# A change to a kernel

A Trainium2 kernel in Tile for eight cores. Each change is traced through the code before it is run; then its result is given, and at the end why.

## The inputs

From the reference program:

~~~python
kernel_name = 'mk_adaln_d1_jaxref_r8_d9799a'
~~~

The reference program's inputs, by name, type and shape, before any split over the cores:

~~~text
L0_attn_x: bfloat16 [8, 512, 128]
L0_attn_Wq: bfloat16 [128, 1024]
L0_attn_Wk: bfloat16 [128, 1024]
L0_attn_Wv: bfloat16 [128, 1024]
L0_attn_Wo: bfloat16 [1024, 128]
L0_attn_rel_emb: bfloat16 [32, 16]
L0_ffn_gate_w: bfloat16 [2, 128]
L0_ffn_w1: bfloat16 [2, 128, 512]
L0_ffn_b1: bfloat16 [2, 512]
L0_ffn_w2: bfloat16 [2, 512, 128]
L0_ffn_b2: bfloat16 [2, 128]
L0_ffn_sw1: bfloat16 [128, 512]
L0_ffn_sb1: bfloat16 [512]
L0_ffn_sw2: bfloat16 [512, 128]
L0_ffn_sb2: bfloat16 [128]
L0_c: bfloat16 [8, 128]
L0_wmod: bfloat16 [128, 768]
~~~

## The kernel

This version passes the check below.

~~~python
import numpy as np
import ml_dtypes
from concourse import mybir
import concourse.bass as bass
from concourse.kernels.custom_comms.mesh import tile_mesh_allgather_device
BF = mybir.dt.bfloat16
HF = mybir.dt.float16
F32 = mybir.dt.float32
AF = mybir.ActivationFunctionType
ALU = mybir.AluOpType
AX = mybir.AxisListType
BUCKET_STARTS = [0, 1, 2, 3, 4, 5, 6, 7, 8, 12, 16, 23, 32, 46, 64, 91]
ALPHA = 3.5
POOL_STEPS = (0, 1, 3, 5, 9, 11, 13)
SHARED_STEPS = (10, 12, 14, 15)
def input_shard_spec():
    b = ("core_a", "core_b", "hbm")
    return {"L0_attn_x": (b, None, None), "L0_c": (b, None)}
def _bucket(d):
    n = -d
    base = 16 if n < 0 else 0
    n = abs(n)
    return base + sum(1 for s in BUCKET_STARTS[1:] if n >= s)
def kernel(tc, ins, outs):
    nc = tc.nc
    x_d, c_d = ins["L0_attn_x"], ins["L0_c"]
    out_d = outs[0]
    groups = [list(range(8))]
    E = mybir.EngineType
    oh = np.zeros((32, 512 + 128), np.float32)
    for i in range(511):
        oh[_bucket(255 - i), i] += 1.0
        oh[15, i] -= 1.0
    oh[31, 512:] += 1.0
    oh[15, 512:] -= 1.0
    oh_d = nc.inline_tensor(oh.astype(ml_dtypes.bfloat16), name="oh_tab")
    eye = np.eye(128, dtype=np.float32)
    rev = np.kron(np.eye(2), np.eye(64)[::-1])
    idh_d = nc.inline_tensor(np.concatenate([eye, rev], 1).astype(np.float16), name="idh_tab")
    idb_d = nc.inline_tensor(eye.astype(ml_dtypes.bfloat16), name="idb_tab")
    with tc.sbuf_pool(name="const", bufs=1) as cp, tc.sbuf_pool(name="work", bufs=2) as wp, \
            tc.psum_pool(name="ps", bufs=1) as ps, tc.manual_schedule(engines={E.PE, E.Activation, E.DVE, E.Pool, E.SP}):
        def mm(out, lhsT, rhs, start, stop, **kw):
            return nc.tensor.matmul(out, lhsT, rhs, start=start, stop=stop, **kw)
        def misc(shape, dtype=F32):
            return ps.tile(shape, dtype, name="m", tag="m", bufs=4)
        def big(shape=(128, 1024), dtype=F32):
            return ps.tile(list(shape), dtype, name="S", tag="S", bufs=2, offset=0)
        def bank(i):
            return ps.tile([128, 2, 256], F32, name=f"B{i}", tag=f"B{i}", bufs=1, offset=2048 * (i ^ 2))
        x = cp.tile([128, 2, 2, 128], BF, name="x")
        ccol = cp.tile([128, 1], BF, name="ccol")
        idhr = cp.tile([128, 256], HF, name="idhr")
        idh = idhr[:, 0:128]
        wmod = cp.tile([128, 6, 128], BF, name="wmod")
        wk = cp.tile([128, 1024], BF, name="wk")
        wq = cp.tile([128, 1024], BF, name="wq")
        wv = cp.tile([128, 1024], BF, name="wv")
        idb = cp.tile([128, 128], BF, name="idb")
        rel = cp.tile([32, 16], BF, name="rel")
        oht = cp.tile([32, 640], BF, name="oht")
        rows = cp.tile([14, 128], BF, name="rows")
        nc.sync.dma_start(out=x[:], in_=x_d[0].rearrange("(h p b) d -> p h b d", p=128, b=2))
        nc.sync.dma_start(out=ccol[:], in_=c_d.rearrange("o d -> d o"))
        nc.gpsimd.dma_start(out=rel[:], in_=ins["L0_attn_rel_emb"][:, :])
        nc.gpsimd.dma_start(out=oht[:], in_=oh_d[:, :])
        wmod_d = ins["L0_wmod"].rearrange("k (s d) -> k s d", s=6)
        nc.sync.dma_start(out=wmod[:, 0:2, :], in_=wmod_d[:, 0:2, :])
        nc.sync.dma_start(out=idhr[:], in_=idh_d[:, :])
        nc.sync.dma_start(out=wk[:], in_=ins["L0_attn_Wk"][:, :])
        nc.sync.dma_start(out=wq[:], in_=ins["L0_attn_Wq"][:, :])
        nc.sync.dma_start(out=wv[:], in_=ins["L0_attn_Wv"][:, :])
        b1z = cp.tile([128, 1536], BF, name="b1z")
        wsrc = cp.tile([128, 512], BF, name="wsrc")
        nc.vector.memset(wsrc[:], 0.0)
        epsc = cp.tile([128, 1], F32, name="epsc")
        nc.vector.memset(epsc[:], 1e-5)
        nc.scalar.preload_act_table_set("natural_log_exp_and_others")
        ones = cp.tile([128, 128], BF, name="ones")
        nc.gpsimd.memset(ones[:], 1.0)
        v = cp.tile([128, 4, 16, 65], HF, name="v")
        nc.gpsimd.memset(v[:, :, :, 64:65], 1.0)
        nc.gpsimd.memset(b1z[:], 0.0)
        ones2 = cp.tile([128, 256], BF, name="ones2")
        nc.gpsimd.memset(ones2[:], 1.0)
        wps_ = [big()]
        def warm(n, w=512):
            for _ in range(n):
                mm(wps_[0][:, 0:w], wsrc[:, 0:128], wsrc[:, 0:w], True, True)
        def ln_stats(blocks, tag):
            n = len(blocks)
            st = wp.tile([128, n, 6], F32, name="st" + tag)
            mv = wp.tile([128, n, 2], F32, name="mv" + tag)
            for i, b in enumerate(blocks):
                nc.vector.bn_stats(st[:, i, :], b)
            for i, b in enumerate(blocks):
                nc.vector.bn_aggr(mv[:, i, :], st[:, i, :])
            return mv
        def ln_rstd(mv, n, tag):
            lv = wp.tile([128, n, 1], F32, name="lv" + tag)
            nc.scalar.activation(lv[:], mv[:, :, 1:2], AF.Ln, bias=epsc[:])
            rs = wp.tile([128, n, 1], F32, name="rs" + tag)
            nc.scalar.activation(rs[:], lv[:], AF.Exp, scale=-0.5)
            return rs
        en = cp.tile([128, 1], F32, name="en")
        sg = cp.tile([128, 1], F32, name="sg")
        shl = cp.tile([128, 2], BF, name="shl")
        xn = cp.tile([128, 4, 128], HF, name="xn")
        modc = cp.tile([128, 2], F32, name="modc")
        modd = cp.tile([128, 2], F32, name="modd")
        ca1, sa, cb1, sb = (t[:, j:j + 1] for t in (modc, modd) for j in range(2))
        hT = cp.tile([128, 512], HF, name="hT")
        def xnorm(eng, h, b, mv, rs):
            eng.tensor_scalar(xn[:, 2 * h + b, :], x[:, h, b, :], mv[:, b, 0:1], rs[:, b, :], ALU.subtract, ALU.mult)
        hTr = cp.tile([128, 512], HF, name="hTr")
        hp_ = {}
        def hperm(h, rev):
            t = misc([128, 2, 128])
            hp_[h, rev] = t[:]
            for b in range(2):
                mm(t[:, b ^ rev, 0:128], xn[:, 2 * h + b, :], idhr[:, rev * 128:rev * 128 + 128], True, True)
        def hmod(h, rev):
            dst = (hTr if rev else hT)[:, h * 256:(h + 1) * 256].rearrange("k (p b) -> k b p", b=2)
            if rev and not h:
                nc.scalar.activation(dst, hp_[h, rev], AF.Identity, bias=sa, scale=ca1)
            else:
                nc.vector.tensor_scalar(dst, hp_[h, rev], ca1, sa, ALU.mult, ALU.add)
        sq = cp.tile([128, 2, 8, 8], BF, name="sq")
        def samples(i):
            w = (wk, wq)[i]
            nc.scalar.activation(sq[:, i], w[:].rearrange("k (p s f) -> k p s f", p=8, f=16)[:, :, :, 0], AF.Abs)
        def modulation(t_p, sc, sh):
            for j, sl in enumerate((sc, sh)):
                for i in range(2):
                    mm(t_p[:, j:j + 1], wmod[:, sl, :], shl[:, i:i + 1], i == 0, i == 1)
        def modulation_copy(t, t_p):
            nc.vector.tensor_scalar(t[:, 0:1], t_p[:, 0:1], 1.0, None, ALU.add)
            nc.vector.tensor_copy(t[:, 1:2], t_p[:, 1:2])
        K = {}
        warm(6)
        modc_p = misc([128, 18])
        L_p = misc([16, 512])
        EL = cp.tile([16, 512], BF, name="EL")
        ed = cp.tile([128, 16, 1], F32, name="ed")
        st = cp.tile([128, 4, 6], F32, name="st")
        mv = [cp.tile([128, 2, 2], F32, name=f"mv{h}") for h in range(2)]
        lv = [cp.tile([128, 2, 1], F32, name=f"lv{h}") for h in range(2)]
        rs = [cp.tile([128, 2, 1], F32, name=f"rs{h}") for h in range(2)]
        def rstd1(h, k):
            if k == 0:
                nc.scalar.activation(lv[h][:], mv[h][:, :, 1:2], AF.Ln, bias=epsc[:])
            else:
                nc.scalar.activation(rs[h][:], lv[h][:], AF.Exp, scale=-0.5)
        nc.scalar.activation(en[:], ccol[:], AF.Exp, scale=-1.0)
        for b in range(2):
            nc.vector.bn_stats(st[:, b, :], x[:, 0, b, :])
        nc.vector.tensor_scalar(en[:], en[:], 1.0, None, ALU.add)
        for b in range(2):
            nc.vector.bn_aggr(mv[0][:, b, :], st[:, b, :])
        nc.vector.reciprocal(sg[:], en[:])
        rstd1(0, 0)
        rstd1(0, 1)
        nc.vector.tensor_tensor(shl[:, 0:1], sg[:], ccol[:], ALU.mult)
        nc.vector.scalar_tensor_tensor(shl[:, 1:2], ccol[:], sg[:], shl[:, 0:1], ALU.mult, ALU.subtract)
        mm(L_p[:, 0:511], rel[:], oht[:, 0:511], True, True)
        mm(modc_p[:, 2:18], oht[:, 512:640], rel[:], True, True)
        nc.scalar.activation(EL[:, 0:511], L_p[:, 0:511], AF.Exp)
        xnorm(nc.vector, 0, 0, mv[0], rs[0])
        xnorm(nc.vector, 0, 1, mv[0], rs[0])
        modulation(modc_p, 1, 0)
        warm(1, 256)
        hperm(0, 1)
        hperm(0, 0)
        modulation_copy(modc, modc_p)
        warm(1)
        for b in range(2):
            nc.vector.bn_stats(st[:, 2 + b, :], x[:, 1, b, :])
        hmod(0, 1)
        hmod(0, 0)
        for b in range(2):
            nc.vector.bn_aggr(mv[1][:, b, :], st[:, 2 + b, :])
        samples(0)
        samples(1)
        nc.scalar.activation(ed[:, :, 0], modc_p[:, 2:18], AF.Exp)
        rstd1(1, 0)
        L_dram = nc.dram_tensor("L_dram", [16, 512], BF)
        E_dram = nc.dram_tensor("E_dram", [16, 512], BF)
        TE = [cp.tile([128, 2, 346], BF, name=f"TE{p}") for p in range(8)]
        def load_T(p, src):
            nc.sync.dma_start(out=TE[p][:], in_=bass.AP(src, 2 * p * 512, [[1, 128], [512, 2], [1, 346]]))
        wo = cp.tile([128, 8, 128], BF, name="wo")
        w1 = cp.tile([128, 3, 512], BF, name="w1")
        w2 = cp.tile([128, 12, 128], BF, name="w2")
        b2 = cp.tile([1, 3, 128], BF, name="b2")
        QT = [[None, None] for _ in range(8)]
        KT = [None] * 8
        def proj_k(p, halves=None, pool=misc):
            if KT[p] is None:
                KT[p] = cp.tile([128, 512], HF, name=f"KT{p}")
            for c in (halves or [slice(0, 512)]):
                t = pool([128, 512])
                mm(t[:, c], wk[:, p * 128:(p + 1) * 128], hTr[:, c], True, True)
                nc.vector.tensor_copy(KT[p][:, c], t[:, c])
        def proj_q(p, hf, copy=None, pool=misc):
            t = pool([128, 256])
            mm(t[:], wq[:, p * 128:(p + 1) * 128], hT[:, hf * 256:hf * 256 + 256], True, True)
            QT[p][hf] = cp.tile([128, 256], HF, name=f"QT{p}_{hf}")
            (copy or nc.vector.tensor_copy)(QT[p][hf][:], t[:])
        def proj_v(b, i, copy=None):
            t = misc([128, 512])
            mm(t[:], hTr[:, b * 128:(b + 1) * 128], wv[:, i * 512:(i + 1) * 512], True, True)
            (copy or nc.vector.tensor_copy)(v[:, b, i * 8:(i + 1) * 8, 0:64], t[:].rearrange("k (h d) -> k h d", d=64))
        vp = cp.tile([128, 2, 16, 65], HF, name="vp")
        R = cp.tile([128, 2, 8, 4], F32, name="R")
        nshift = cp.tile([128, 8], F32, name="nshift")
        BAND = [{}, {}]
        for hf in range(2):
            for kb in range(4):
                lo = max(hf * 256, (kb - 1) * 128)
                hi = min(hf * 256 + 256, kb * 128 + 218)
                if hi > lo:
                    BAND[hf][kb] = (lo - hf * 256, lo - kb * 128 + 128, hi - lo)
        ctxn = [cp.tile([128, 2, 1024], HF, name=f"ctxn{h}") for h in range(2)]
        NS = 16
        St, Pt = {}, {}
        def scores(s, j):
            hf, p = divmod(s, 8)
            S = St[s, j] = big()
            for i in range(2):
                kb = 2 * j + i
                for h in range(2):
                    r = slice(64 * h, 64 * h + 64)
                    mm(S[:, h * 512 + i * 256:h * 512 + i * 256 + 256], KT[p][r, kb * 128:(kb + 1) * 128], QT[p][hf][r, :],
                       i == 0, False, tile_position=(64 * h, 0), skip_group_check=True)
        def expo(s, j):
            P = Pt[s, j] = wp.tile([128, 2, 2, 256], BF, name="P", tag="P", bufs=12)
            nc.scalar.activation(P[:].rearrange("k a b q -> k (a b q)"), St.pop((s, j))[:], AF.Exp, bias=nshift[:, s % 8:s % 8 + 1])
        def mult(s, j):
            hf, p = divmod(s, 8)
            for i in range(2):
                if 2 * j + i in BAND[hf]:
                    q0, t0, w = BAND[hf][2 * j + i]
                    eng = nc.gpsimd if s in POOL_STEPS or (s in SHARED_STEPS and 2 * j + i == 3) else nc.vector
                    band = Pt[s, j][:, :, i, q0:q0 + w]
                    eng.tensor_tensor(band, band, TE[p][:, :, t0:t0 + w], ALU.mult)
        def ctx_sum(s, C, kbs, first):
            hf, p = divmod(s, 8)
            for n, kb in enumerate(kbs):
                for qb in range(2):
                    for h in range(2):
                        vt = vp[:, kb - 2] if (kb > 2 * hf + qb + 1) else v[:, kb]
                        mm(C[:, qb * 2 + h, :], Pt[s, kb // 2][:, h, kb % 2, qb * 128:(qb + 1) * 128], vt[:, 2 * p + h, :],
                           first and n == 0 and qb == 0 and h == 0, not first and n == 1, skip_group_check=True)
        def ctx(s):
            hf, p = divmod(s, 8)
            C = misc([128, 4, 65])
            for qb in range(2):
                for h in range(2):
                    for kb in range(4):
                        vt = vp[:, kb - 2] if (kb > 2 * hf + qb + 1) else v[:, kb]
                        mm(C[:, qb * 2 + h, :], Pt[s, kb // 2][:, h, kb % 2, qb * 128:(qb + 1) * 128], vt[:, 2 * p + h, :],
                           kb == 0, kb == 3)
            ctx_norm(s, C)
        def ctx_norm(s, C):
            hf, p = divmod(s, 8)
            del Pt[s, 0], Pt[s, 1]
            nc.vector.reciprocal(R[:, hf, p, :], C[:, :, 64])
            nc.vector.tensor_tensor(
                ctxn[hf][:, :, p * 128:(p + 1) * 128].rearrange("k q (h d) -> k q h d", h=2),
                C[:, :, 0:64].rearrange("k (q h) d -> k q h d", q=2),
                R[:, hf, p, :].rearrange("k (q h o) -> k q h o", q=2, o=1).to_broadcast([128, 2, 2, 64]), ALU.mult)
        late = {}
        def late_a():
            m_p = misc([128, 4])
            modulation(m_p[:, 0:2], 4, 3)
            modulation(m_p[:, 2:4], 2, 5)
            mg = late["m"] = cp.tile([128, 4], F32, name="mg")
            nc.vector.tensor_copy(mg[:], m_p[:])
            rT_p = misc([128, 14], BF)
            nc.tensor.transpose(rT_p[:], rows[:], idb[0:14, 0:14])
            rT = K["rT"] = cp.tile([128, 14], F32, name="rT")
            nc.vector.tensor_copy(rT[:], rT_p[:])
        lo, g = cp.tile([128, 2], F32, name="lo"), cp.tile([128, 2], F32, name="g")
        gh = cp.tile([128, 2, 2], BF, name="gh")
        late_dve = [
            lambda: nc.vector.tensor_scalar(lo[:], late["m"][:, 2:4], -0.25, None, ALU.min),
            lambda: nc.vector.scalar_tensor_tensor(g[:], late["m"][:, 2:4], 0.25, lo[:], ALU.max, ALU.subtract),
            lambda: nc.vector.scalar_tensor_tensor(g[:], late["m"][:, 2:4], 0.0, g[:], ALU.is_ge, ALU.mult),
            lambda: nc.vector.tensor_tensor(g[:], g[:], lo[:], ALU.add),
            lambda: nc.vector.tensor_copy(gh[:, 0, :], g[:]),
            lambda: nc.vector.tensor_tensor(gh[:, 1, :], g[:], gh[:, 0, :], ALU.subtract),
            lambda: modulation_copy(modd, late["m"][:, 0:2]),
        ]
        def late_g():
            gr = K["gr"] = cp.tile([128, 4, 128], BF, name="gr")
            nc.gpsimd.tensor_copy(gr[:], gh[:].rearrange("k t s -> k (t s)").unsqueeze(2).to_broadcast([128, 4, 128]))
        def late_h():
            rT = K["rT"]
            ng = cp.tile([128, 1], F32, name="ng")
            g0r = K["g0r"] = cp.tile([128, 2, 128], BF, name="g0r")
            nc.gpsimd.tensor_copy(g0r[:, 0, :], rT[:, 12:13].to_broadcast([128, 128]))
            nc.gpsimd.tensor_scalar(ng[:], rT[:, 13:14], -1.0, None, ALU.mult)
            nc.gpsimd.tensor_copy(g0r[:, 1, :], ng[:].to_broadcast([128, 128]))
        def late_b():
            g_p = misc([128, 2, 128])
            for s in range(2):
                for t in range(2):
                    mm(g_p[:, s, :], K["gr"][:, 2 * t + s, :], idb[:], t == 0, t == 1)
            ga = K["ga"] = cp.tile([128, 256], F32, name="ga")
            nc.vector.tensor_copy(ga[:], g_p[:].rearrange("k a d -> k (a d)"))
        def late_c():
            ga = K["ga"]
            wos = K["wos"] = cp.tile([128, 8, 128], BF, name="wos")
            nc.gpsimd.tensor_tensor(wos[:], wo[:], ga[:, 0:128].unsqueeze(1).to_broadcast([128, 8, 128]), ALU.mult)
        def late_d(es):
            if "w2s" not in K:
                K["w2s"] = cp.tile([128, 12, 128], BF, name="w2s")
            c = slice(4 * es[0], 4 * es[-1] + 4)
            nc.gpsimd.tensor_tensor(K["w2s"][:, c], w2[:, c], K["ga"][:, 128:256].unsqueeze(1).to_broadcast([128, 4 * len(es), 128]), ALU.mult)
        def late_e():
            bt = misc([128, 128])
            for e in range(3):
                mm(bt[:], ones[0:1, :], b2[:, e, :], e == 0, e == 2)
            b2r = K["b2r"] = cp.tile([128, 128], F32, name="b2r")
            nc.vector.tensor_tensor(b2r[:], bt[:], K["ga"][:, 128:256], ALU.mult)
        ctxT = [cp.tile([128, 8, 256], HF, name=f"ctxT{h}") for h in range(2)]
        W = [{}, {}]
        def tr(hf, p0, n, copy=None, pool=misc):
            tp = pool([128, n, 256], HF)
            for i in range(n):
                for qb in range(2):
                    nc.tensor.transpose(tp[:, i, qb * 128:(qb + 1) * 128],
                                        ctxn[hf][:, qb, (p0 + i) * 128:(p0 + i + 1) * 128], idh[:])
            (copy or nc.vector.tensor_copy)(ctxT[hf][:, p0:p0 + n, :], tp[:])
        def attn_out(hf, pairs=range(8)):
            w = W[hf]
            if 0 in pairs:
                w["o_p"] = misc([128, 2, 128])
            for p in pairs:
                for b in range(2):
                    mm(w["o_p"][:, b, :], ctxT[hf][:, p, b::2], K["wos"][:, p, :], p == 0 and b == 0, False, skip_group_check=True)
        def x1_stats(hf):
            w = W[hf]
            for b in range(2):
                mm(w["o_p"][:, b, :], idb[:], x[:, hf, b, :], False, True, skip_group_check=True)
            st = wp.tile([128, 2, 6], F32, name="st2", tag="st2")
            w["mv"] = wp.tile([128, 2, 2], F32, name="mv2", tag="mv2")
            for b in range(2):
                nc.vector.bn_stats(st[:, b, :], w["o_p"][:, b, :])
            for b in range(2):
                nc.vector.bn_aggr(w["mv"][:, b, :], st[:, b, :])
        def x1_keep(hf):
            w = W[hf]
            x1b = w["x1b"] = wp.tile([128, 258], F32, name="x1b", tag="x1b")
            if hf == 0:
                nc.gpsimd.memset(x1b[:, 256:258], 0.0)
            nc.vector.tensor_tensor(x1b[:, 0:256].rearrange("k (b d) -> k b d", b=2), w["o_p"][:],
                                    K["b2r"][:].unsqueeze(1).to_broadcast([128, 2, 128]), ALU.add)
        def ln2_rstd(hf):
            W[hf]["rs"] = ln_rstd(W[hf]["mv"], 2, "2")
        def ln2_norm(hf):
            w = W[hf]
            w["n2"] = wp.tile([128, 2, 128], HF, name="n2", tag="n2")
            for b in range(2):
                nc.vector.tensor_scalar(w["n2"][:, b, :], w["o_p"][:, b, :], w["mv"][:, b, 0:1], w["rs"][:, b, :], ALU.subtract, ALU.mult)
        def ln2_mod(hf):
            w = W[hf]
            h2_p = misc([128, 256], HF)
            for b in range(2):
                nc.tensor.transpose(h2_p[:, b * 128:(b + 1) * 128], w["n2"][:, b, :], idh[:])
            h2 = w["h2"] = wp.tile([128, 256], HF, name="h2", tag="h2")
            nc.vector.tensor_scalar(h2[:], h2_p[:], cb1, sb, ALU.mult, ALU.add)
            w["hid"] = wp.tile([128, 12, 256], BF, name="hid", tag="hid")
        def gate(hf):
            w = W[hf]
            h2 = w["h2"]
            gd = misc([128, 256])
            for t in range(2):
                mm(gd[:], K["g0r"][:, t, :], h2[:], t == 0, t == 1)
            mk = w["mk"] = wp.tile([128, 2, 256], HF, name="mk", tag="mk")
            nc.vector.scalar_tensor_tensor(mk[:, 0, :], gd[:], 0.0, h2[:], ALU.is_ge, ALU.mult)
            nc.vector.tensor_tensor(mk[:, 1, :], h2[:], mk[:, 0, :], ALU.subtract)
        def hidden(hf, k, hp, eng, later=None, start=True):
            w = W[hf]
            e, ch = divmod(k, 4)
            rhs = w["h2"][:] if e == 2 else w["mk"][:, e, :]
            mm(hp, w1[:, e, ch * 128:(ch + 1) * 128], rhs, start, True, skip_group_check=not start)
            rT = K["rT"]
            def relu():
                if eng is nc.scalar:
                    nc.scalar.activation(w["hid"][:, k, :], hp, AF.Relu, bias=rT[:, k:k + 1])
                else:
                    nc.vector.tensor_scalar(w["hid"][:, k, :], hp, rT[:, k:k + 1], 0.0, ALU.add, ALU.max)
            if later is None:
                relu()
            else:
                later.append(relu)
        def hidden_bias(t, g):
            for i in range(2):
                k = ORDER[2 * g + i]
                mm(t[:, i, :], b1z[:, k * 128:(k + 1) * 128], ones2[:], i == 0, False, skip_group_check=True)
        def hidden_fill(t, g):
            for i in range(2):
                k = ORDER[2 * g + i]
                nc.scalar.activation(t[:, i, :], wsrc[:, 0:256], AF.Identity, bias=K["rT"][:, k:k + 1])
        def hidden_sum(hf, t, g):
            w = W[hf]
            for i in range(2):
                e, ch = divmod(ORDER[2 * g + i], 4)
                rhs = w["h2"][:] if e == 2 else w["mk"][:, e, :]
                mm(t[:, i, :], w1[:, e, ch * 128:(ch + 1) * 128], rhs, False, True, skip_group_check=True)
        def hidden_relu(hf, t, g, eng):
            k = ORDER[2 * g]
            o = W[hf]["hid"][:, k:k + 2, :]
            if eng is nc.scalar:
                nc.scalar.activation(o, t[:], AF.Relu)
            else:
                nc.vector.tensor_scalar(o, t[:], 0.0, None, ALU.max)
        ORDER = [8, 9, 10, 11, 0, 1, 2, 3, 4, 5, 6, 7]
        def down(hf, ks=range(12), pool=misc):
            w = W[hf]
            if 0 in ks:
                w["f_p"] = pool([128, 258])
            for n in ks:
                for b in range(2):
                    mm(w["f_p"][:, b * 128:b * 128 + 128], w["hid"][:, ORDER[n], b * 128:(b + 1) * 128], K["w2s"][:, ORDER[n], :],
                       n == 0 and b == 0, n == 11, skip_group_check=True)
            if 11 in ks and hf == 0:
                mm(w["f_p"][:, 256:258], ones[:], K["bad"][:], False, True, skip_group_check=True)
        def finish(hf):
            w = W[hf]
            n = 256 if hf else 258
            w["fin"] = wp.tile([128, 258], BF, name="fin", tag="fin")
            nc.vector.tensor_tensor(w["fin"][:, 0:n], w["f_p"][:, 0:n], w["x1b"][:, 0:n], ALU.add)
        def send(hf, n):
            m = 128 // n
            c = 256 if hf else 258
            pieces = [wp.tile([m, 8, c], BF, name=f"every{n}{hf}{i}") for i in range(n)]
            with tc.collective(replica_groups=groups, shared_outs=[t[:] for t in pieces], sems=n) as cc:
                incs = [cc.remote_dma_broadcast_einops(t[:], W[hf]["fin"][i * m:(i + 1) * m, 0:c], remote_sem=cc.sems[i], repeat="R p f -> S p R f")
                        for i, t in enumerate(pieces)]
                for i, t in enumerate(pieces):
                    cc.wait_inc(cc.sems[i], incs[i], acquire=[t[:]])
            for i, t in enumerate(pieces):
                t0 = hf * 256 + i * 2 * m
                nc.sync.dma_start(out=out_d[:, t0:t0 + 2 * m, :].rearrange("r (p b) d -> p r (b d)", b=2), in_=t[:, :, 0:256])
            return pieces[0]
        def check_rows():
            mx = wp.tile([128, 2], F32, name="mx")
            nc.vector.tensor_reduce(mx[:, 0:1], R[:], AX.XYZ, ALU.max)
            nc.vector.tensor_reduce(mx[:, 1:2], R[:], AX.XYZ, ALU.min)
            bad = wp.tile([128, 2], BF, name="bad")
            nc.gpsimd.tensor_scalar(bad[:, 0:1], mx[:, 0:1], 1e30, None, ALU.is_gt)
            nc.gpsimd.tensor_scalar(bad[:, 1:2], mx[:, 1:2], 1e-30, None, ALU.is_lt)
            K["bad"] = bad
        def exact_attention():
            l_p = misc([16, 512])
            mm(l_p[:, 0:511], rel[:], oht[:, 0:511], True, True)
            L = wp.tile([16, 512], BF, name="L")
            nc.vector.tensor_copy(L[:, 0:511], l_p[:, 0:511])
            nc.sync.dma_start(out=L_dram[:, 0:511], in_=L[:, 0:511])
            for p in range(8):
                load_T(p, L_dram)
            d_p = misc([128, 16])
            mm(d_p[:], oht[:, 512:640], rel[:], True, True)
            dl = wp.tile([128, 16], F32, name="dl")
            nc.vector.tensor_copy(dl[:], d_p[:])
            for h in range(16):
                p, r = h // 2, slice(64 * (h % 2), 64 * (h % 2) + 64)
                for q in range(4):
                    hf, qb = divmod(q, 2)
                    S = misc([128, 512])
                    band = [kb for kb in range(4) if abs(kb - q) <= 1]
                    mm(S[:], QT[p][hf][r, qb * 128:(qb + 1) * 128], KT[p][r, :], True, False, tile_position=(64 * (h % 2), 0), skip_group_check=True)
                    for kb in band:
                        t0 = (q - kb) * 128 + 128
                        w = min(128, 346 - t0)
                        mm(S[0:w, kb * 128:(kb + 1) * 128], TE[p][:, h % 2, t0:t0 + w], idb[:], False, kb == band[-1], skip_group_check=True)
                    sb = wp.tile([128, 512], F32, name="xs", tag="xs")
                    far = min(512, (q + 2) * 128)
                    nc.vector.tensor_copy(sb[:, 0:far], S[:, 0:far])
                    if far < 512:
                        nc.vector.tensor_scalar(sb[:, far:512], S[:, far:512], dl[:, h:h + 1], None, ALU.add)
                    m = wp.tile([128, 3], F32, name="xm", tag="xm")
                    nc.vector.tensor_reduce(m[:, 0:1], sb[:], AX.X, ALU.max)
                    nc.vector.tensor_scalar(m[:, 1:2], m[:, 0:1], -1.0, None, ALU.mult)
                    Pq = wp.tile([128, 512], HF, name="xp", tag="xp")
                    nc.scalar.activation(Pq[:], sb[:], AF.Exp, bias=m[:, 1:2])
                    Pt_p = misc([128, 4, 128], HF)
                    for kb in range(4):
                        nc.tensor.transpose(Pt_p[:, kb, :], Pq[:, kb * 128:(kb + 1) * 128], idh[:])
                    Pk = wp.tile([128, 4, 128], HF, name="xk", tag="xk")
                    nc.vector.tensor_copy(Pk[:], Pt_p[:])
                    C = misc([128, 65])
                    for kb in range(4):
                        mm(C[:], Pk[:, kb, :], v[:, kb, h, :], kb == 0, kb == 3)
                    nc.vector.reciprocal(m[:, 2:3], C[:, 64:65])
                    nc.vector.tensor_scalar(ctxn[hf][:, qb, h * 64:(h + 1) * 64], C[:, 0:64], m[:, 2:3], None, ALU.mult)
        def count(every):
            cnt = wp.tile([1, 1], F32, name="cnt")
            nc.vector.tensor_reduce(cnt[:], every[0:1, :, 256:258], AX.XYZ, ALU.add)
            cnti = wp.tile([1, 1], mybir.dt.int32, name="cnti")
            nc.vector.tensor_copy(cnti[:], cnt[:])
            return cnti
        def fallback(cnti):
            rv = nc.values_load(cnti[:], min_val=0, max_val=4096)
            with tc.If(rv > 0):
                exact_attention()
                for hf in range(2):
                    tr(hf, 0, 4)
                    tr(hf, 4, 4)
                    attn_out(hf)
                    x1_stats(hf)
                    x1_keep(hf)
                    ln2_rstd(hf)
                    ln2_norm(hf)
                    ln2_mod(hf)
                    gate(hf)
                    for k in range(12):
                        hp = misc([128, 256])
                        hidden(hf, k, hp[:], nc.vector)
                    down(hf)
                    finish(hf)
                    send(hf, 1)
        A_, B_ = slice(0, 256), slice(256, 512)
        proj_k(0, [A_])
        proj_q(0, 0, nc.scalar.copy)
        rstd1(1, 1)
        abs_p = misc([128, 16])
        for i in range(8):
            mm(abs_p[:], ones[:], sq[:, :, :, i], i == 0, i == 7)
        absk = cp.tile([128, 8], F32, name="absk")
        nc.vector.tensor_scalar(absk[:], abs_p[:, 0:8], -ALPHA * np.pi / 2048, None, ALU.mult)
        nc.vector.tensor_tensor(nshift[:], absk[:], abs_p[:, 8:16], ALU.mult)
        xnorm(nc.vector, 1, 0, mv[1], rs[1])
        proj_q(1, 0, nc.scalar.copy)
        scores(0, 0)
        expo(0, 0)
        xnorm(nc.vector, 1, 1, mv[1], rs[1])
        proj_k(1, [A_])
        hperm(1, 1)
        v00 = misc([128, 512])
        mm(v00[:], hTr[:, 0:128], wv[:, 0:512], True, True)
        scores(1, 0)
        hmod(1, 1)
        proj_k(0, [B_])
        proj_k(1, [B_])
        for h in range(2):
            e = EL[h:h + 1, 0:346]
            nc.sync.dma_start(out=TE[0][:, h, :], in_=bass.AP(e.tensor, e.offset, [e.ap[0], [1, 128], [1, 346]]))
        nc.sync.dma_start(out=E_dram[:, 0:511], in_=EL[:, 0:511])
        nc.sync.dma_start(out=wmod[:, 2:6, :], in_=wmod_d[:, 2:6, :])
        nc.sync.dma_start(out=idb[:], in_=idb_d[:, :])
        for p in range(1, 8):
            load_T(p, E_dram)
        nc.sync.dma_start(out=b1z[0:1, 0:1024], in_=ins["L0_ffn_b1"].rearrange("(o e) h -> o (e h)", o=1))
        nc.sync.dma_start(out=b1z[0:1, 1024:1536], in_=ins["L0_ffn_sb1"].rearrange("(o h) -> o h", o=1))
        nc.sync.dma_start(out=rows[0:8, :], in_=ins["L0_ffn_b1"].rearrange("e (c p) -> (e c) p", p=128))
        nc.sync.dma_start(out=rows[8:12, :], in_=ins["L0_ffn_sb1"].rearrange("(c p) -> c p", p=128))
        nc.sync.dma_start(out=rows[12:14, :], in_=ins["L0_ffn_gate_w"][:, :])
        nc.sync.dma_start(out=wo[:], in_=ins["L0_attn_Wo"].rearrange("(c p) d -> p c d", p=128))
        nc.sync.dma_start(out=w1[:, 0:2, :], in_=ins["L0_ffn_w1"].rearrange("e d h -> d e h"))
        nc.sync.dma_start(out=w1[:, 2, :], in_=ins["L0_ffn_sw1"][:, :])
        nc.sync.dma_start(out=w2[:, 0:8, :], in_=ins["L0_ffn_w2"].rearrange("e (c p) d -> p (e c) d", p=128))
        nc.sync.dma_start(out=w2[:, 8:12, :], in_=ins["L0_ffn_sw2"].rearrange("(c p) d -> p c d", p=128))
        nc.sync.dma_start(out=b2[:, 0:2, :], in_=ins["L0_ffn_b2"].rearrange("(o e) d -> o e d", o=1))
        nc.sync.dma_start(out=b2[:, 2, :], in_=ins["L0_ffn_sb2"].rearrange("(o d) -> o d", o=1))
        def vprime(i, kbs=(0, 1)):
            for kb in kbs:
                o = vp[:, kb, 8 * i:8 * i + 8]
                nc.gpsimd.tensor_tensor(o, v[:, 2 + kb, 8 * i:8 * i + 8], ed[:, 8 * i:8 * i + 8].to_broadcast([128, 8, 65]), ALU.mult)
        hA = list(ORDER)
        later = []
        def hid(eng=nc.vector):
            hp = misc([128, 256])
            hidden(0, hA.pop(0), hp[:], eng, later if eng is nc.scalar else None)
        K_, Q_, V_ = (lambda p: lambda: proj_k(p)), (lambda p, h: lambda: proj_q(p, h)), (lambda b, i: lambda: proj_v(b, i))
        QA = lambda p: lambda: proj_q(p, 0, nc.scalar.copy)
        def hid2(t):
            for i in range(2):
                hidden(0, hA.pop(0), t[:, i, :], nc.scalar, later, start=i == 0)
        C_ = lambda s: lambda: ctx(s)
        call = lambda f, *a: lambda: f(*a)
        hidS = call(hid, nc.scalar)
        work = {
            0: [],
            1: [lambda: nc.vector.tensor_copy(v[:, 0, 0:8, 0:64], v00[:].rearrange("k (h d) -> k h d", d=64)), QA(2), K_(2)],
            2: [V_(1, 0), Q_(3, 0), K_(3)],
            3: [V_(2, 0), V_(3, 0), call(vprime, 0)],
            4: [QA(4), K_(4), late_a],
            5: [V_(2, 1)],
            6: [QA(5), K_(5), V_(3, 1)],
            7: [V_(0, 1)],
            8: [QA(6), K_(6), C_(0)],
            9: [late_g, C_(1), call(vprime, 1, [0]), call(hperm, 1, 0), call(hmod, 1, 0)],
            10: [QA(7), K_(7), C_(2), call(vprime, 1, [1]), call(mult, 5, 0)],
            11: [V_(1, 1), call(mult, 5, 1), C_(3)],
            12: [Q_(0, 1), late_b],
            13: [C_(4), late_c],
            14: [Q_(1, 1), late_e, call(late_d, (0, 1))],
            15: [C_(5)],
            16: [Q_(2, 1), C_(6), call(late_d, (2,))],
            17: [call(tr, 0, 0, 4)],
            18: [Q_(3, 1), C_(7), late_h],
            19: [call(attn_out, 0, range(4))],
            20: [Q_(4, 1), call(tr, 0, 4, 4)],
            21: [C_(8)],
            22: [Q_(5, 1), call(attn_out, 0, range(4, 8)), call(x1_stats, 0), call(x1_keep, 0)],
            23: [C_(9), call(ln2_rstd, 0)],
            24: [call(ln2_norm, 0), Q_(6, 1), C_(10)],
            25: [call(ln2_mod, 0)],
            26: [Q_(7, 1), call(gate, 0), hid],
            27: [hid, C_(11)],
            28: [hid, C_(12)],
            29: [call(tr, 1, 0, 4), hid],
            30: [C_(13)],
            31: [lambda: hid2(bank(0))],
        }
        unit = lambda u: (u % 2, u // 2) if u < 4 else (u // 2, u % 2 ^ (u // 2 == NS - 1))
        for u in range(2 * NS):
            s, j = unit(u)
            if u and u + 1 < 2 * NS:
                scores(*unit(u + 1))
            if u:
                expo(*unit(u))
            while later:
                later.pop(0)()
            if s in POOL_STEPS and s != 5:
                mult(s, j)
            if u and unit(u - 1)[0] not in POOL_STEPS:
                mult(*unit(u - 1))
            for f in work[u]:
                f()
            if u > 4 and late_dve:
                late_dve.pop(0)()
                if u in (6, 7):
                    late_dve.pop(0)()
        def flush():
            while later:
                later.pop(0)()
        mult(*unit(2 * NS - 1))
        ctx(NS - 2)
        flush()
        attn_out(1, range(4))
        tr(1, 4, 2, nc.scalar.copy)
        C15 = misc([128, 4, 65])
        ctx_sum(NS - 1, C15, (0, 1), True)
        ctx_sum(NS - 1, C15, (2, 3), False)
        tr(1, 6, 1, nc.scalar.copy)
        ctx_norm(NS - 1, C15)
        check_rows()
        hid2(bank(1))
        attn_out(1, [4, 5])
        tr(1, 7, 1)
        flush()
        attn_out(1, [6])
        hid2(bank(2))
        attn_out(1, [7])
        x1_stats(1)
        flush()
        hid2(bank(3))
        flush()
        ln2_rstd(1)
        x1_keep(1)
        down(0)
        ln2_norm(1)
        finish(0)
        every = send(0, 1)
        tiles = [bank(i) for i in range(4)]
        for g in range(3):
            hidden_fill(tiles[g], g)
        ln2_mod(1)
        tiles += [misc([128, 2, 256]) for g in range(2)]
        for g in (3, 4, 5):
            hidden_bias(tiles[g], g)
        gate(1)
        f = [misc([128, 128]) for b in range(2)]
        def down1(g):
            for b in range(2) if g == 5 else [None]:
                for n in (2 * g, 2 * g + 1):
                    for c in range(2) if b is None else [b]:
                        mm(f[c][:], W[1]["hid"][:, ORDER[n], c * 128:(c + 1) * 128], K["w2s"][:, ORDER[n], :],
                           n == 0, n == 11, skip_group_check=True)
        def step(g, eng):
            hidden_sum(1, tiles[g], g)
            hidden_relu(1, tiles[g], g, eng)
        step(0, nc.scalar)
        step(1, nc.scalar)
        step(2, nc.vector)
        step(3, nc.scalar)
        down1(0)
        step(4, nc.vector)
        step(5, nc.scalar)
        for g in range(1, 6):
            down1(g)
        cnti = count(every)
        fin = W[1]["fin"] = wp.tile([128, 258], BF, name="fin", tag="fin")
        for b in range(2):
            c = slice(b * 128, b * 128 + 128)
            nc.vector.tensor_tensor(fin[:, c], f[b][:], W[1]["x1b"][:, c], ALU.add)
        send(1, 4)
        fallback(cnti)
~~~

## The check

Each version is built for the chip and then run in the instruction-level simulator with its race detector on. The run must end, and the outputs must be finite and agree with the reference within bounds. A version can fail by a data race, a semaphore race, a deadlock, NaN or inf, wrong values, a read of memory that it has not written, or a refusal by the build. The simulator fills memory that was never written with NaN and refuses most reads of bytes that still belong to an earlier tile. Tile gives a tile its slot at its first write; tiles of one tag take their slots in the order in which the code first writes them, while other ready work may be reordered; a deadlock over slots is found when the kernel is built.

## Change 1, to the kernel above

~~~diff
--- before.py
+++ after.py
@@ -584,11 +584,11 @@
         hidS = call(hid, nc.scalar)
         work = {
             0: [],
-            1: [lambda: nc.vector.tensor_copy(v[:, 0, 0:8, 0:64], v00[:].rearrange("k (h d) -> k h d", d=64)), QA(2), K_(2)],
-            2: [V_(1, 0), Q_(3, 0), K_(3)],
-            3: [V_(2, 0), V_(3, 0), call(vprime, 0)],
-            4: [QA(4), K_(4), late_a],
-            5: [V_(2, 1)],
+            1: [lambda: nc.vector.tensor_copy(v[:, 0, 0:8, 0:64], v00[:].rearrange("k (h d) -> k h d", d=64)), K_(2)],
+            2: [QA(2), V_(1, 0), K_(3)],
+            3: [Q_(3, 0), V_(2, 0), V_(3, 0), call(vprime, 0)],
+            4: [QA(4), K_(4)],
+            5: [V_(2, 1), late_a],
             6: [QA(5), K_(5), V_(3, 1)],
             7: [V_(0, 1)],
             8: [QA(6), K_(6), C_(0)],
@@ -631,7 +631,7 @@
                 mult(*unit(u - 1))
             for f in work[u]:
                 f()
-            if u > 4 and late_dve:
+            if u > 5 and late_dve:
                 late_dve.pop(0)()
                 if u in (6, 7):
                     late_dve.pop(0)()
~~~

### Trace

1. The diff, in order.
   - `work[1]` loses `QA(2)`. This touches tile `QT2_0` and one `m` PSUM allocation.
   - `work[2]` becomes `QA(2), V_(1, 0), K_(3)` and loses `Q_(3, 0)`.
   - `work[3]` starts with `Q_(3, 0)`.
   - `work[4]` loses `late_a`, and `work[5]` gains it after `V_(2, 1)`. This touches `mg`, `rT` and two `m` allocations.
   - The gate on `late_dve` goes from `u > 4` to `u > 5`. This touches `lo`, `g`, `gh` and `modd`.

2. Does `QT[2][0]` exist before its first use? `unit(u)` gives u=0 (0,0), 1 (1,0), 2 (0,1), 3 (1,1), 4 (2,0), 5 (2,1), 6 (3,0), 7 (3,1), 8 (4,0). `scores(*unit(u + 1))` is issued at the top of trip u. So `scores(2, 0)` is issued in trip 3, and `QA(2)` now runs at the end of trip 2. `K_(2)` is still in trip 1. Both operands are written earlier in program order.

3. Does `QT[3][0]` exist in time? `scores(3, 0)` is issued at the top of trip 5. `Q_(3, 0)` is in trip 3 and `K_(3)` in trip 2, so this closes with a trip to spare. `QT[4][0]` is needed in trip 7 and is still written in trip 4.

4. Does the `m` ring (`bufs=4`) still turn? `proj_q`, `proj_k` and `proj_v` each allocate, matmul and copy out within one call. `v00` is held from before the loop and is read by the first entry of `work[1]`, which did not move. `late_a` opens `m_p` and then `rT_p`, and each is drained by a `nc.vector.tensor_copy` in the same function. No allocation stays open across the moved entries, so no slot cycle appears.

5. Are `late_a`'s inputs and users in order? `wmod[:, 2:6, :]`, `idb` and `rows` are loaded by `nc.sync.dma_start` lines issued before the loop, and moving the reader later does not upset that. The users of `late["m"]` are the `late_dve` lambdas. Trip 5 writes `mg` in `work[5]`, and the first pop is now in trip 6. That side is sound. `K["rT"]` is first wanted by `late_h` in trip 18.

6. Where does each `late_dve` entry land? Numbering them: 0 `lo`, 1 to 3 the `g` steps, 4 `gh[:, 0, :]`, 5 `gh[:, 1, :]`, 6 `modd`.
   - Before the change: trip 5 popped 0; trip 6 popped 1, 2; trip 7 popped 3, 4; trip 8 popped 5; trip 9 popped 6.
   - After the change: trip 6 pops 0, 1; trip 7 pops 2, 3 (the line `if u in (6, 7)` is unchanged); trip 8 pops 4; trip 9 pops 5; trip 10 pops 6.
   - The first pop was lost and nothing makes it up.

7. Who reads `gh`? `late_g` does: `nc.gpsimd.tensor_copy(gr[:], gh[:].rearrange("k t s -> k (t s)")...)`. It reads all four columns, t=0 and t=1. It is the first entry of `work[9]`. Within a trip, `for f in work[u]: f()` comes before `late_dve.pop(0)()`. When `late_g` is emitted in trip 9, entry 4 has written `gh[:, 0, :]` in trip 8. Entry 5, the only writer of `gh[:, 1, :]`, is emitted after it in the same trip.

8. Could dependency tracking put the write first? The dependencies follow the order in which the code emits the accesses. The later write of `gh[:, 1, :]` therefore becomes a write after a read and waits for the Pool copy. DVE and Pool are also both under `manual_schedule`. The order is fixed, so this is not a race.

9. Could the bytes have been written otherwise? `gh = cp.tile([128, 2, 2], BF, name="gh")` has its own name in a `bufs=1` pool. No memset covers it. Columns 2 and 3 per partition are unwritten memory at the read. Left to run on, their NaN would pass through `gr` into `late_b`, whose matmul t=1 takes `K["gr"][:, 2 * t + s, :]`, and on into `ga`, `wos`, `w2s` and every output.

10. Does entry 6 come late as well? `modd` is now written in trip 10, and its first reader is `ln2_mod(0)` in trip 25. That closes.

11. Weighing: the Q projection moves and the `late_a` move hold. The shifted gate pushes the write of the low half of `gh` behind `late_g` on every schedule. The first thing met should be the Pool copy reading never-written SBUF bytes. NaN in the outputs is the same fault seen further downstream, and ranks second.

Verdict before the run: it reads memory that it has not written, or goes out of bounds (chance of passing: 3 in 100).

### Result

The version read memory that it had not written, or went out of bounds.

~~~text
concourse.bass_interp.WorkerFailure: Worker process crashed during simulation: 1 (exit code 1), 2 (exit code 1), 3 (exit code 1), 4 (exit code 1), 5 (exit code 1), 6 (exit code 1), 7 (exit code 1), 8 (exit code 1)
Worker 1 raised RuntimeError: Attempt to read data for sbuf tensor gh_224 (id: 60) accessed memory that's partially uninitialized
(The other workers' errors are in this exception's `raised`, and on stderr.)
~~~

## Trying a fix

Steps 6, 7 and 9 found this fault. The message's `gh_224` is the tile `gh`, and "partially uninitialized" fits its unwritten half `gh[:, 1, :]` when `late_g` reads it. A repair must emit entry 5 by trip 8; widening the double pop does so and keeps the later start.

~~~diff
--- before.py
+++ after.py
@@ -634,5 +634,5 @@
             if u > 5 and late_dve:
                 late_dve.pop(0)()
-                if u in (6, 7):
+                if u in (6, 7, 8):
                     late_dve.pop(0)()
         def flush():
~~~

Trips 6, 7 and 8 now pop entries 0 and 1, 2 and 3, 4 and 5; trip 9 pops 6. Both halves of `gh` are written before `late_g` in trip 9, and `mg` is written in trip 5 before entry 0. Seven entries cover the three double pops and the single one, so no pop meets an empty list. The remaining risk is a second fault in the moved projections or `late_a`, which seems small because every consumer still follows its producer. Chance of passing: 95 in 100.

The patched version passed the check.

The run confirms that one more pop in trip 8 suffices; the patched version was not run on a chip. It cures the fault and gives up no part of the change, though entries 5 and 6 return to their old trips, 8 and 9. "A repair must emit entry 5 by trip 8" is too strong: `late_g` could instead move to `work[10]`, still ahead of `late_b` in trip 12.

## Why change 1 failed

The check's description names a read of memory that the version has not written among the ways to fail, and by step 8 a write emitted after that read cannot serve it. Before the change, the pop in trip 5 put entry 5 in trip 8, one trip ahead of its reader.

A chip would be harmed too (not run). By the code's order, `gr` would take leftover SBUF bytes in place of the gate's residual, and these reach `ga`, `wos` and `w2s`.

The trace in hindsight. The forecast was right. Steps 6 and 7 decided it, and step 9 closed the escape by finding no memset over the tile. The patched version keeps the Q projection moves and the move of `late_a` to `work[5]`, so its simulator pass supports steps 2 to 5. It also keeps the gate `u > 5`, so the later start is sound once the lost pop is made up. The NaN that step 9 traces onward was never reached.

To carry over. When a change moves the start of a queue, or the number of pops in a trip, recount the trip in which each entry lands. Compare it with every reader placed in a fixed trip, including whether the reader is emitted before or after the pop within that trip.
